# A change to a kernel

A Trainium2 kernel in raw Bass. Each change is traced through the code before it is run; then its result is given, and at the end why.

## The inputs

From the reference program:

~~~python
kernel_name = 'mk_cond_resid_d2_seqx_r4_2562d1'
~~~

The reference program's inputs, by name, type and shape:

~~~text
x: float32 [64, 64, 512]
cond_2048: float32 [64, 512]
L0_cond_W_ih: float32 [512, 1536]
L0_cond_W_hh: float32 [512, 1536]
L0_cond_b_ih: float32 [1536]
L0_cond_b_hh: float32 [1536]
L1_cond_ada_w: float32 [512, 3072]
L1_cond_ada_b: float32 [3072]
L1_cond_qkv_w: float32 [512, 6144]
L1_cond_qkv_b: float32 [6144]
L1_cond_out_w: float32 [2048, 512]
L1_cond_out_b: float32 [512]
L1_cond_ffn_w1: float32 [512, 2048]
L1_cond_ffn_b1: float32 [2048]
L1_cond_ffn_w2: float32 [2048, 512]
L1_cond_ffn_b2: float32 [512]
~~~

## The kernel

This version passes the check below. Parts that the changes do not touch are left out, as marked.

~~~python
from contextlib import ExitStack
import concourse.bass as bass
from concourse import mybir
ALU = mybir.AluOpType
ACT = mybir.ActivationFunctionType
AX = mybir.AxisListType
F32 = mybir.dt.float32
F32R = mybir.dt.float32r
def gru_then_transformer(nc, x, cond, w_ih, w_hh, b_ih, b_hh, ada_w, ada_b, qkv_w, qkv_b,
                         out_w, out_b, ffn_w1, ffn_b1, ffn_w2, ffn_b2, out):
    B, T, D = x.shape
    P = 128
    KC = D // P
    GT = 1024
    kept = ExitStack()
    with kept:
        adaT = kept.enter_context(nc.sbuf_tensor("adaT", [P, 4, KC, B], F32))
        ident = kept.enter_context(nc.sbuf_tensor("ident", [P, P], F32))
        columns = kept.enter_context(nc.sbuf_tensor("columns", [P, 88], F32))
        xT = [kept.enter_context(nc.sbuf_tensor(f"xnT_{h}", [P, KC, GT], F32R)) for h in ("hi", "lo")]
        shared = [kept.enter_context(nc.sbuf_tensor(f"shared_{h}", [P, 3 * KC * D], F32R)) for h in ("hi", "lo")]
        res_dram = nc.dram_tensor("res_dram", [B, T, D], F32, kind="Internal").ap()
        gate_dram = nc.dram_tensor("gate_dram", [2, B, D], F32, kind="Internal").ap()
        recurrence(nc, x, cond, w_ih, w_hh, b_ih, b_hh, ada_w, ada_b, qkv_w, qkv_b, ffn_b1, res_dram, gate_dram,
                   adaT, ident, columns, xT, shared)
        transformer(nc, qkv_w, qkv_b, out_w, out_b, ffn_w1, ffn_w2, ffn_b2, res_dram, gate_dram, adaT,
                    ident, columns, xT, shared, out)
def weights_shared(shared):
    parts = [t[:, n:n + 2048].rearrange("p (k n) -> p k n", k=4) for t in shared for n in (0, 2048, 4096)]
    return parts[0:2], parts[2:4], parts[4:6]
def recurrence(nc, x, cond, w_ih, w_hh, b_ih, b_hh, ada_w, ada_b, qkv_w, qkv_b, ffn_b1, res_dram, gate_dram,
               adaT, ident, columns, xT, shared):
    B, T, D = x.shape
    P = 128
    KC = D // P
    G3 = 3 * D
    HD = D // 2
    PAIRS = T // 2
    R, N, Z = range(3)
    COL = {R: 0, N: 2 * D, Z: D}
    ADA_SLOT = {0: 0, 1: 1, 3: 2, 4: 3}
    SEQS = 16
    SLOT = T // 8
    SLOTS = T // SLOT
    EPS = 1e-6
    def slot_at(s, offset):
        j = (s - offset) // SLOT
        return j if (s - offset) % SLOT == 0 and 0 <= j < SLOTS - 1 else None
    ctx = ExitStack()
    with ctx:
        def sb(name, shape, dt=F32):
            return ctx.enter_context(nc.sbuf_tensor(name, shape, dt))
        def ps(name):
            return ctx.enter_context(nc.psum_tensor(name, [P, 512], F32))
        def sem(name):
            return ctx.enter_context(nc.semaphore(name))
        wih_hi, wih_lo = (t[:].rearrange("p (k n) -> p k n", k=KC) for t in shared)
        wq, wk, _ = weights_shared(shared)
        whh = sb("whh", [P, KC, G3])
        raw = sb("raw", [P, 6 * KC * D])
# ... lines 61 to 115 left out
        def wait(eng, s, value):
            if value > 0:
                eng.wait_ge(s, value)
        def fold(c):
            return slice(c * B, (c + 1) * B), slice(c * HD, (c + 1) * HD)
        ps_hT = [t[:, 0:P].rearrange("p (c b) -> p c b", c=2) for t in (ps_hT0, ps_gate[Z])]
        hT_v = hT[:].rearrange("p (c i) m -> p i c m", c=2)
        condT_v = condT[:].rearrange("p (c i) b -> p i c b", c=2)
        def slot_columns(t, j):
            return t[:].rearrange("p k (b t) -> p k t b", t=T)[:, :, j * SLOT:(j + 1) * SLOT, :]
        def slot_rows(a):
            return a[:].rearrange("p (k t b) -> p k t b", k=KC, b=SEQS)
        def qk_chunk(n):
            cols = slice(n % 2 * 256, (n % 2 + 1) * 256)
            first = (0, qkv_w.shape[1] // 3)[n // 2] + n % 2 * 256
            return (qkv_w[:, first:first + 256].rearrange("(k p) n -> p k n", p=P),
                    *(w[:, :, cols] for w in (wq, wk)[n // 2]))
        block = ctx.enter_context(nc.Block())
        @block.sync
        def _(sp):
            def load_res(p, d):
                for c in range(2):
                    parts, cols = fold(c)
                    sp.dma_start(x_res[d][parts, :], x[:, 2 * p + d, cols]).then_inc(s_xres[d], 16)
            def load_pair(p):
                for e in range(2):
                    sp.dma_start(x_pair[p % 2][e * B:(e + 1) * B, :], x[:, 2 * p + e, :]).then_inc(s_xpair[p % 2], 16)
            def load_slot(j, steps):
                for d in range(2):
                    sp.wait_ge(s_store[d], 32 * (j * SLOT + steps) // 2)
                wait(sp, s_ln_xn, j)
                for i in range(steps):
                    sp.dma_start(ln_x[i * SEQS:(i + 1) * SEQS, :], res_dram[0:SEQS, j * SLOT + i, :]).then_inc(s_ln_in, 16)
# ... lines 149 to 155 left out
            for c in range(2 * KC):
# ... lines 157 to 162 left out
                sp.dma_start(to[:, k], w[k * P:(k + 1) * P, :]).then_inc(s[k], 16)
                for tile, b, g, half in biases[3 * (c - 3):3 * (c - 2)] if c >= 3 else []:
                    first = COL[g] + half * HD
                    sp.dma_start(tile[fold(half)[0], :], b[first:first + HD].partition_broadcast(B))\
                        .then_inc(s_bias_in, 16)
            for first, rows, b in ((0, 24, ada_b), (24, 48, qkv_b), (72, 16, ffn_b1)):
                sp.dma_start(bias_rows[first:first + rows, :], b.rearrange("(r p) -> r p", p=P)).then_inc(s_rows, 16)
            for d in range(2):
                load_res(0, d)
# ... lines 172 to 174 left out
            for s in range(T):
# ... lines 176 to 180 left out
                if p + 1 < PAIRS:
                    load_res(p + 1, d)
                if d == 0 and p + 2 < PAIRS:
                    sp.wait_ge(s_xtr, p + 1)
                    load_pair(p + 2)
# ... lines 186 to 209 left out
        def _(pool):
# ... lines 211 to 220 left out
            def scale_of(j):
                pool.wait_ge(s_ln_mv, j + 1)
                nc.gpsimd.tensor_tensor(veps[:], mv[:, 1:2], eps[:], ALU.add).then_inc(s_ln_veps, 1)
                nc.gpsimd.tensor_tensor(less_mean[:], mv[:, 0:1], minus[:], ALU.mult).then_inc(s_ln_mean, 1)
                pool.wait_ge(s_ln_veps, j + 1)
                wait(pool, s_ln_xn, j)
                nc.gpsimd.tensor_tensor(rstd[:], veps[:], mhalf[:], ALU.pow).then_inc(s_ln_rstd, 1)
                pool.wait_ge(s_ln_rstd, j + 1)
                pool.wait_ge(s_ln_mean, j + 1)
                nc.gpsimd.tensor_tensor(shift_by[:], less_mean[:], rstd[:], ALU.mult).then_inc(s_ln_shift, 1)
            def add_bias(g, s):
                p, d = s // 2, s % 2
                pool.wait_ge(s_gi_raw[g], p + 1)
                gi = gi_r[p % 2][d] if g == R else (gi_n if g == N else gi_z)[d]
                bias = {R: bias_r, N: bias_n, Z: bias_z}[g]
                nc.gpsimd.tensor_tensor(gi[:], gi[:], bias[:], ALU.add).then_inc(s_gi[g], 1)
            def add_res(s):
                p, d = s // 2, s % 2
                pool.wait_ge(s_h, s + 1)
                pool.wait_ge(s_xres[d], 32 * (p + 1))
                wait(pool, s_store[d], 32 * p)
                nc.gpsimd.tensor_tensor(xh[d][:], x_res[d][:], h[d][:], ALU.add).then_inc(s_xh, 1)
# ... lines 243 to 245 left out
            for s in range(T):
# ... lines 247 to 256 left out
                add_bias(Z, s)
                if s % 2 == 1 and s + 1 < T:
                    pool.wait_ge(s_gi[Z], s + 1)
                    add_bias(R, s + 1)
# ... lines 261 to 268 left out
        def _(act):
            def take_hT(n):
                act.wait_ge(s_htr, 2 * n + 1)
                nc.scalar.copy(hT_v[:, 0], ps_hT[0]).then_inc(s_hT[0], 1)
            def take_xT():
                nc.scalar.copy(xT_hi[:], ps_xT[:].rearrange("p (k b) -> p k b", k=KC)).then_inc(s_xT_hi, 1)
            def take_gi(g, p):
                act.wait_ge(s_gi_mm, 3 * p + g + 1)
                for d in range(2):
                    half = slice(d * B, (d + 1) * B)
                    gi = gi_r[p % 2][d] if g == R else (gi_n if g == N else gi_z)[d]
                    for c in range(2):
                        last = nc.scalar.copy(gi[fold(c)[0], :], ps_gi[g][half, fold(c)[1]])
                last.then_inc(s_gi_raw[g], 1)
            act.wait_ge(s_xtr, 1)
# ... lines 284 to 292 left out
            def take_slot(j):
                act.wait_ge(s_ln_aff, j + 1)
                nc.scalar.copy(slot_columns(xT[0], j), slot_rows(ln_t)).then_inc(s_ln_hi, 1)
            def scale_slot(j):
                act.wait_ge(s_ln_shift, j + 1)
                wait(act, s_ln_T, j)
                nc.scalar.activation(ln_xn[:], ln_x[:], ACT.Identity, bias=shift_by[:], scale=rstd[:]).then_inc(s_ln_xn, 1)
# ... lines 300 to 332 left out
        def _(dve):
            def take_hT(n):
                dve.wait_ge(s_htr, 2 * n + 2)
                nc.vector.tensor_copy(hT_v[:, 1], ps_hT[1]).then_inc(s_hT[1], 1)
            def take_xT_lo():
                nc.vector.tensor_tensor(xT_lo[:], ps_xT[:].rearrange("p (k b) -> p k b", k=KC),
                                        xT_hi[:].bitcast(F32), ALU.subtract).then_inc(s_xT_lo, 1)
            def take_ada(i):
                nc.vector.scalar_tensor_tensor(
                    out=adaT[:, ADA_SLOT[i]], in0=ps_ada[i][:, 0:KC * B].rearrange("p (k b) -> p k b", k=KC),
                    scalar=float(i in (1, 4)), in1=adab_col[:, i, :].unsqueeze(2).broadcast_to([P, KC, B]),
                    op0=ALU.add, op1=ALU.add).then_inc(s_ada, 1)
            def moments(j):
                dve.wait_ge(s_ln_in, 16 * (SLOT * (j + 1) + (2 if j == SLOTS - 1 else 0)))
                nc.vector.bn_stats(stat[:], ln_x[:]).then_inc(s_ln_moments, 1)
                dve.wait_ge(s_ln_moments, j + 1)
                dve.nop(nofuse=True)
                wait(dve, s_ln_shift, j)
                nc.vector.bn_aggr(mv[:], stat[:]).then_inc(s_ln_mv, 1)
            def ada_term(i):
                return adaT[:, i, :, 0:SEQS].unsqueeze(2).broadcast_to([P, KC, SLOT, SEQS])
            def slot_factor(j):
                dve.wait_ge(s_ln_T, j + 1)
                wait(dve, s_ln_lo, j)
                nc.vector.tensor_tensor(slot_rows(ln_t), slot_rows(ps_xT), ada_term(1), ALU.mult).then_inc(s_ln_scaled, 1)
            def slot_shift(j):
                dve.wait_ge(s_ln_scaled, j + 1)
                nc.vector.tensor_tensor(slot_rows(ln_t), slot_rows(ln_t), ada_term(0), ALU.add).then_inc(s_ln_aff, 1)
            def slot_low(j):
                dve.wait_ge(s_ln_hi, j + 1)
                nc.vector.tensor_tensor(slot_columns(xT[1], j), slot_rows(ln_t), slot_columns(xT[0], j).bitcast(F32),
                                        ALU.subtract).then_inc(s_ln_lo, 1)
            def lower_qk(n):
                _, hi, lo = qk_chunk(n)
                dve.wait_ge(s_qk_hi, n + 1)
                nc.vector.tensor_tensor(lo, raw_qk[n].rearrange("p (k n) -> p k n", k=KC), hi.bitcast(F32), ALU.subtract)\
                    .then_inc(s_qk_lo, 1)
# ... lines 370 to 379 left out
            for s in range(T):
# ... lines 381 to 386 left out
                if j is not None:
                    moments(j)
                if d == 0 and p + 1 < PAIRS:
                    dve.wait_ge(s_xT_hi, p + 2)
                    take_xT_lo()
# ... lines 392 to 444 left out
            slot_low(SLOTS - 1)
        @block.tensor
        def _(pe):
            def turn_h(d):
                for i, to in enumerate((ps_hT0, ps_gate[Z])):
                    nc.tensor.transpose(to[:, 0:P], h[d][:, i * P:(i + 1) * P], ident[:]).then_inc(s_htr, 1)
            def turn_x(p):
                pe.wait_ge(s_xpair[p % 2], 32 * (p // 2 + 1))
                for k in range(KC):
                    last = nc.tensor.transpose(ps_xT[:, k * P:(k + 1) * P], x_pair[p % 2][:, k * P:(k + 1) * P], ident[:])
                last.then_inc(s_xtr, 1)
            def project_x(g, ks):
                for k in ks:
                    for n, (a, w) in enumerate(((xT_hi, wih_hi), (xT_hi, wih_lo), (xT_lo, wih_hi))):
                        last = nc.tensor.matmul(ps_gi[g][:], a[:, k, :], w[:, k, COL[g]:COL[g] + D],
                                                start=(k == 0 and n == 0), stop=(k == KC - 1 and n == 2))
                if ks[-1] == KC - 1:
                    last.then_inc(s_gi_mm, 1)
            def project_slice(g, k):
                for c in range(2):
                    first = COL[g] + c * HD
                    last = nc.tensor.matmul(ps_gate[g][fold(c)[0], 0:HD], hT[:, k, :], whh[:, k, first:first + HD],
                                            start=(k == 0), stop=(k == KC - 1))
                return last
            def project_h(g, s):
                for k in (0, 2, 1, 3):
                    if g == R and k < 2:
                        pe.wait_ge(s_hT[k], s + 1)
                    if g == N and k == 0 and s == 2:
                        pe.wait_ge(s_cols, 1)
                    last = project_slice(g, k)
                last.then_inc(s_gate, 1)
            def first_gates():
                pe.wait_ge(s_hT[0], 1)
                pe.wait_ge(s_hT[1], 1)
                pe.wait_ge(s_condT, 2)
                for k in range(KC):
                    pe.wait_ge(s_whh[k], 16)
                    for g in (R, N, Z):
                        last = project_slice(g, k)
                        if k == KC - 1:
                            last.then_inc(s_gate, 1)
            def project_cond(i):
                pe.wait_ge(s_ada_raw[i], 16)
                for c in range(KC):
                    for k in range(KC):
                        for half in range(2):
                            at = c * P + half * B
                            last = nc.tensor.matmul(ps_ada[i][half * B:(half + 1) * B, c * B:(c + 1) * B],
                                                    ada_raw[:, i, k, at:at + B], condT[:, k, :],
                                                    start=(k == 0), stop=(k == KC - 1))
                last.then_inc(s_ada_mm, 1)
            def project_gates(ks):
                for k in ks:
                    for n, i in enumerate((2, 5)):
                        last = nc.tensor.matmul(ps_ada[i][n * B:(n + 1) * B, :], condT[:, k, :], ada_raw[:, i, k, :],
                                                start=(k == 0), stop=(k == KC - 1))
                if ks[-1] == KC - 1:
                    last.then_inc(s_ada_mm, 1)
            def turn_slot(j):
                pe.wait_ge(s_ln_xn, j + 1)
                for k in range(KC):
                    last = nc.tensor.transpose(ps_xT[:, k * P:(k + 1) * P], ln_xn[:, k * P:(k + 1) * P], ident[:])
                last.then_inc(s_ln_T, 1)
            pe.wait_ge(s_ident, 1)
# ... lines 510 to 519 left out
            for s in range(T):
                p, d = s // 2, s % 2
                last = p == PAIRS - 1
                if d == 0 and not last:
                    pe.wait_ge(s_xT_lo, p + 1)
                    if s in (8, 10):
# ... lines 526 to 535 left out
                if s == 1:
                    pe.wait_ge(s_hn, 2)
                    pe.wait_ge(s_rows, 48)
                    nc.tensor.transpose(ps_gate[N][:, 0:88], bias_rows[:], ident[0:88, 0:88]).then_inc(s_rowsT, 1)
                if s in (7, 9):
                    pe.wait_ge(s_xT_lo, p + 2)
# ... lines 542 to 561 left out
                if s + 1 < T:
                    pe.wait_ge(s_h, s + 1)
                    turn_h(d)
                if not last and d == 0:
                    pe.wait_ge(s_gi_raw[N], p + 1)
                    project_x(N, [0, 1])
# ... lines 568 to 573 left out
def transformer(nc, qkv_w, qkv_b, out_w, out_b, ffn_w1, ffn_w2, ffn_b2, res_dram, gate_dram, adaT,
                ident, columns, xT, shared, out):
    B, T, D = res_dram.shape
    P = 128
    KC = D // P
    H, DH = 16, 128
    HQ = 4
    QUADS = H // HQ
    GT = 1024
    HALF = GT // 2
    GROUPS = B * T // GT
    TILES = GT // P
    PAIRS = TILES // 2
    INNER = H * DH
    W = HQ * P
    SCALE = float(DH) ** -0.5
    EPS = 1e-6
    RAW = 3
    BANKS = 3
    FIN = 4
    LATE = TILES // 2
    VISITS = (0, 1, 2, 3, 2)
    HALVES = ((0, 0), (0, 1), (1, 0), (1, 1), (2, 0), (3, 0), (3, 1), (4, 1))
    BLOCKS = [(v, 2 * hf + mm) for v, hf in HALVES for mm in range(2)]
    QUARTERS = ((0, 0), (1, 0), (0, 1), (1, 1), (2, 0), (2, 1), (3, 0), (3, 1))
    rows = res_dram.rearrange("b t d -> (b t) d")
    out_rows = out.rearrange("b t d -> (b t) d")
    ORDER = ("gate", "norm", "scale", "shift", "lturn", "halve")
    def ln_slots(g, which, tiles):
        stages = [([[("gate", g, which, t)]] if which == 2 else []) +
                  [[("norm", g, which, t)], [("scale", g, which, t)],
                   [("lturn", g, which, t), ("shift", g, which, t)], [("halve", g, which, t)]] for t in tiles]
        slots = [[] for _ in range(len(tiles) + len(stages[0]) - 1)]
        for i, tile in enumerate(stages):
            for n, stage in enumerate(tile):
                slots[i + n] += stage
        return [sorted(x, key=lambda st: -ORDER.index(st[0])) for x in slots]
    def mix(units, *sides):
        sides = [list(s) for s in sides]
        for n, u in enumerate(units):
            yield u
            for s in sides:
                if s:
                    yield from s.pop(0)
        for s in sides:
            for slot in s:
                yield from slot
    def split(g, name, *parts):
        return [[("split", g, name, p)] for p in parts]
    def attention(g):
        prev = None
        for i, (v, hf) in enumerate(HALVES):
            new = i == 0 or HALVES[i - 1][0] != v
            for mm in range(2):
# ... lines 628 to 636 left out
                if prev:
                    yield ("lower", g, *prev)
                yield ("soft", g, v, m)
                side, late = [], []
                if new and mm == 0 and v and ahead:
                    side = [[]] + split(g, ("V", v), 0, 1)
                elif new and mm == 1:
                    side = split(g, ("O", v), 0, 1)
                if mm == 1 and i + 2 < len(HALVES) and HALVES[i + 2][0] != HALVES[i + 1][0]:
                    late = split(g, ("Q", HALVES[i + 2][0]), 0) + split(g, ("K", HALVES[i + 2][0]), 0)
                if mm == 0 and i + 1 < len(HALVES) and HALVES[i + 1][0] != v:
                    late = split(g, ("Q", HALVES[i + 1][0]), 1) + split(g, ("K", HALVES[i + 1][0]), 1)
                if i == 6 and mm == 1:
                    late = [[]] * 3 + split(g, ("V", 4), 0, 1)
                if i == 7:
# ... lines 652 to 657 left out
                else:
# ... lines 659 to 662 left out
                    yield from mix(outs, late)
                if new and i + 1 < len(HALVES) and mm == 1 and HALVES[i + 1][0] != v:
                    yield ("bv", g, HALVES[i + 1][0])
                elif not new and mm == 1 and i + 1 < len(HALVES):
                    yield ("bv", g, HALVES[i + 1][0])
                prev = (v, m)
        yield from [("gate", g, 2, 4), ("gate", g, 2, 5), ("pv", g, *prev), ("lower", g, *prev)]
    def ffn(g):
        last_group = g == GROUPS - 1
        def fp(f, hf):
            return [("Fp", g, f, hf, m) for m in range(HQ)]
        def fo(f, hf):
            return [("Fo", g, f, hf, i) for i in range(HQ)]
        def ln(t, *what):
            return [(w, g, 2, t) for w in what]
        def pairs(a, b):
            return [u for pair in zip(a, b) for u in pair]
# ... lines 680 to 699 left out
        yield from mix(pairs(fp(3, 1), fo(3, 0)), [x for slot in ln1[1:5] for x in (slot, [])], side)
# ... lines 701 to 707 left out
        side = split(g + 1, ("K", 0), 0) + split(g + 1, ("Q", 0), 1) + split(g + 1, ("K", 0), 1)
        yield from mix(fo(3, 1), ln1[5:], side)
        yield from first_projections(g + 1)
        for i in range(HQ):
            yield ("fin", g, LATE + i)
    def first_projections(g):
        yield from mix([("P", g, 0, j) for j in range(8)], ln_slots(g, 1, [4, 5, 6, 7]) if g else [],
                       [[]] * 3 + split(g, ("V", 0), 0) + [[]] + split(g, ("V", 0), 1))
        yield ("bv", g, 0)
    def all_steps():
        yield from first_projections(0)
        for g in range(GROUPS):
            yield from attention(g)
            yield from ffn(g)
    steps = list(all_steps())
    UNITS = ("P", "V", "O", "Fp", "Fo")
    place = {}
    taken = {"ACT": [], "DVE": []}
    def count_steps():
        seen = {}
        by_act = by_dve = 0
        for st in steps:
            kind = "unit" if st[0] in UNITS else st[0]
            place[st] = seen.get(kind, 0)
            seen[kind] = place[st] + 1
            if kind == "unit":
                by_act += st[0] in ("P", "Fp")
                by_dve += st[0] in ("V", "O", "Fo")
                taken["ACT"].append(by_act)
                taken["DVE"].append(by_dve)
    count_steps()
    unit_steps = [st for st in steps if st[0] in UNITS]
    ln_steps = [st for st in steps if st[0] == "norm"]
    ln2_place = {st: n for n, st in enumerate(st for st in ln_steps if st[2] == 2)}
    fp_place = {st: n for n, st in enumerate(st for st in unit_steps if st[0] == "Fp")}
    split_steps = [st for st in steps if st[0] == "split"]
    def ln_n(st):
        return place[("norm", *st[1:])]
    def ln2_n(g, t):
        return ln2_place[("norm", g, 2, t)]
    def half_visit(v, m):
        return HALVES.index((v, m // 2))
    def last_visit(t):
        return 3 if t < LATE else 4
    def last_tile(v):
        return LATE - 1 if v == 2 else TILES - 1
    def done(*unit):
        return place[unit] + 1
    ctx = ExitStack()
    with ctx:
        def sb(name, shape, dt=F32):
            return ctx.enter_context(nc.sbuf_tensor(name, shape, dt))
        def ps(name):
            return ctx.enter_context(nc.psum_tensor(name, [P, 512], F32))
        def sem(name):
            return ctx.enter_context(nc.semaphore(name))
        y = sb("y", [P, TILES, D])
        wq, wk, wv = weights_shared(shared)
        wo = [sb(f"wo_{h}", [P, KC, W], F32R) for h in ("hi", "lo")]
        raw = [sb(f"raw{i}", [P, 2 * W]) for i in range(RAW)]
        qT = [sb(f"qT{i}", [P, HQ, HALF]) for i in range(2)]
        kT = [sb(f"kT{i}", [P, HQ, HALF]) for i in range(2)]
        at = [sb(f"at_{h}", [P, 4, W], F32R) for h in ("hi", "lo")]
        v_sb = [sb(f"v{i}", [P, W]) for i in range(2)]
        soft = sb("soft", [P, 512])
        pT = sb("pT", [P, 512])
        row_max, row_sum, row_rec = (sb(n, [P, 8]) for n in ("row_max", "row_sum", "row_rec"))
        xr = [sb(f"xr{i}", [P, D]) for i in range(2)]
        gt = [sb(f"gt{i}", [P, D]) for i in range(2)]
        xn = [sb(f"xn{i}", [P, D]) for i in range(2)]
        tmp = sb("tmp", [P, D])
        stat, mv = sb("stat", [P, 6]), [sb(f"mv{i}", [P, 2]) for i in range(2)]
        eps, mhalf, minus, veps, less_mean = (sb(n, [P, 1]) for n in ("eps", "mhalf", "minus", "veps", "less_mean"))
        rstd, shift_by = ([sb(f"{n}{i}", [P, 1]) for i in range(2)] for n in ("rstd", "shift_by"))
        qkvb, f1b = columns[:, 24:24 + 3 * H], columns[:, 24 + 3 * H:24 + 4 * H]
        bv, ob, b2 = (sb(n, [P, D])[:] for n in ("bv", "ob", "b2"))
        F1_IN, F2_IN = (wq, wo, wv, wq), (wv, wq, wo, wv)
        ps_u = [ps(f"ps_u{i}") for i in range(BANKS)]
        ps_s, ps_pt, ps_ln = ps("ps_s"), ps("ps_pt"), ps("ps_ln")
        ps_pv = [ps(f"ps_pv{i}") for i in range(2)]
        s_unit, s_act_took, s_dve_took = sem("s_unit"), sem("s_act_took"), sem("s_dve_took")
        s_raw = [sem(f"s_raw{i}") for i in range(RAW)]
        s_w_hi, s_w_lo = sem("s_w_hi"), sem("s_w_lo")
        s_score, s_turned, s_head = sem("s_score"), sem("s_turned"), sem("s_head")
        s_max, s_less, s_exp, s_sum, s_rec, s_prob = (sem(f"s_{n}") for n in ("max", "less", "exp", "sum", "rec", "prob"))
        s_pT, s_at_hi, s_at_lo = sem("s_pT"), sem("s_at_hi"), sem("s_at_lo")
        s_hid_lo = sem("s_hid_lo")
        s_xr, s_gt = [sem(f"s_xr{i}") for i in range(2)], [sem(f"s_gt{i}") for i in range(2)]
        s_moments, s_mv, s_veps, s_less_mean, s_rstd, s_shift_by, s_xn = (
            sem(f"s_{n}") for n in ("moments", "mv", "veps", "less_mean", "rstd", "shift_by", "xn"))
        s_lnT, s_scaled, s_aff, s_xhi, s_xlo = (sem(f"s_{n}") for n in ("lnT", "scaled", "aff", "xhi", "xlo"))
        s_added, s_gated, s_x2, s_twice = sem("s_added"), sem("s_gated"), sem("s_x2"), sem("s_twice")
        s_kept = [sem(f"s_kept{i}") for i in range(2)]
        s_sum_here, s_gate_here = [sem(f"s_sum_here{i}") for i in range(FIN)], [sem(f"s_gate_here{i}") for i in range(FIN)]
        s_end_gated, s_end, s_stored = sem("s_end_gated"), sem("s_end"), sem("s_stored")
        s_const, s_bv, s_fill = sem("s_const"), sem("s_bv"), sem("s_fill")
        def wait(eng, s, value):
            if value > 0:
                eng.wait_ge(s, value)
        def wait_bank(eng, st):
            n = place[st] - BANKS
            if n < 0:
                return
            if unit_steps[n][0] in ("P", "Fp"):
                eng.wait_ge(s_act_took, taken["ACT"][n])
            else:
                eng.wait_ge(s_dve_took, taken["DVE"][n])
        def bank(st):
            return ps_u[place[st] % BANKS]
        def chunk(name, part):
            what, i = name
            cols = slice(part * 2 * P, (part + 1) * 2 * P)
            ks = slice(part * 2, part * 2 + 2)
            if what in ("Q", "K", "F1"):
                if what != "F1":
                    i = VISITS[i]
                w, at_col = {"Q": (qkv_w, i * W), "K": (qkv_w, INNER + i * W), "F1": (ffn_w1, i * W)}[what]
                src = w[:, at_col + part * 2 * P:at_col + (part + 1) * 2 * P].rearrange("(k p) n -> p k n", p=P)
                dst = F1_IN[i] if what == "F1" else wk if what == "K" else wq
                return src, [d[:, :, cols] for d in dst], KC
            if what == "V":
                w = qkv_w[:, 2 * INNER + VISITS[i] * W:2 * INNER + (VISITS[i] + 1) * W]
            elif what == "O":
                w = out_w[VISITS[i] * W:(VISITS[i] + 1) * W, :]
            else:
                w = ffn_w2[i * W:(i + 1) * W, :]
            dst = F2_IN[i] if what == "F2" else wv if what == "V" else wo
            return w.rearrange("(k p) n -> p k n", p=P)[:, ks, :], [d[:, ks, :] for d in dst], 2
        def region_read(g, name, part):
            what, i = name
            if what in ("Q", "K"):
                if i > 0:
                    return done("P", g, HALVES.index((i - 1, last_tile(i - 1) // LATE)), 4 * part + 3)
                if g == 0:
                    return 0
                return done("Fp", g - 1, 3, 1, 2 * part + 1) if what == "Q" else done("Fo", g - 1, 3, 0, HQ - 1)
            if what == "V":
                if i > 0:
                    return done("V", g, i - 1, last_tile(i - 1))
                return done("Fo", g - 1, 3, 1, HQ - 1) if g else 0
            if what == "O":
                if i > 0:
                    return done("O", g, i - 1, last_tile(i - 1))
                return done("Fo", g - 1, 2, 1, HQ - 1) if g else 0
            if what == "F1":
                return (done("P", g, len(HALVES) - 1, 4 * part + 3), done("O", g, len(VISITS) - 1, TILES - 1),
                        done("Fo", g, 0, 1, HQ - 1), done("Fo", g, 1, 1, HQ - 1))[i]
            return (done("V", g, len(VISITS) - 1, TILES - 1), done("Fp", g, 0, 1, HQ - 1),
                    done("Fp", g, 1, 1, HQ - 1), done("Fp", g, 2, 1, HQ - 1))[i]
        def chunk_ready(g, name, part):
            return place[("split", g, name, part)] + 1
        def ln_columns(t):
            return slice(t * P, (t + 1) * P)
        def hid(f, hf):
            return (wk, at)[QUARTERS.index((f, hf)) % 2]
        def score_cols(i, c, s):
            return ((i * 2 + c) * 2 + s) * T
        block = ctx.enter_context(nc.Block())
        @block.sync
        def _(sp):
            def load_chunk(n):
                _, g, name, part = split_steps[n]
                src, _, k = chunk(name, part)
                wait(sp, s_w_lo, n - RAW + 1)
                sp.dma_start(raw[n % RAW][:].rearrange("p (k n) -> p k n", k=k), src).then_inc(s_raw[n % RAW], 16)
            def load_gate(dst, which, g, t, s):
                for i in range(2):
                    row = gate_dram[which, 2 * (g * TILES + t) + i, :]
                    sp.dma_start(dst[i * T:(i + 1) * T, :], row.partition_broadcast(T)).then_inc(s, 16)
            def load_ln(n):
                _, g, which, t = ln_steps[n]
                b = n % 2
                if n >= 2:
# ... lines 881 to 883 left out
                    else:
                        sp.wait_ge(s_kept[b], 16 * kept_before(n))
                sp.dma_start(xr[b][:], rows[(g * TILES + t) * P:(g * TILES + t + 1) * P, :]).then_inc(s_xr[b], 16)
                if which == 2:
                    n2 = ln2_n(g, t)
                    wait(sp, s_gated, n2 - 1)
                    load_gate(gt[n2 % 2][:], 0, g, t, s_gt[n2 % 2])
            def kept_before(n):
                return sum(1 for m in range(n % 2, n, 2) if ln_steps[m][2] == 2)
            def load_fin(g, t):
                n = g * TILES + t
                for st in range(2):
                    sp.wait_ge(s_kept[st], 16 * ((g + 1) * LATE))
                sp.dma_start(qT[1][:, t % FIN, :], rows[n * P:(n + 1) * P, :]).then_inc(s_sum_here[t % FIN], 16)
                load_gate(kT[1][:, t % FIN, :], 1, g, t, s_gate_here[t % FIN])
            load_ln(0)
# ... lines 900 to 904 left out
            for st in steps:
                what, g = st[0], st[1]
                if what == "split" and place[st] + RAW < len(split_steps):
                    load_chunk(place[st] + RAW)
                elif what == "bv":
                    v = st[2]
                    q = VISITS[v]
                    if g or v:
                        before = ("V", g, v - 1, last_tile(v - 1)) if v else ("V", g - 1, len(VISITS) - 1, TILES - 1)
                        sp.wait_ge(s_dve_took, taken["DVE"][place[before]])
                    sp.dma_start(bv, qkv_b[2 * INNER + q * W:2 * INNER + (q + 1) * W].partition_broadcast(P))\
                        .then_inc(s_bv, 16)
                elif what == "scale":
                    n = ln_n(st)
                    if st[2] == 2:
                        t = st[3]
                        sp.wait_ge(s_twice, ln2_n(g, t) + 1)
                        sp.dma_start(rows[(g * TILES + t) * P:(g * TILES + t + 1) * P, :], xr[n % 2][:])\
                            .then_inc(s_kept[n % 2], 16)
                    if n + 2 < len(ln_steps):
# ... lines 925 to 984 left out
        def _(act):
            for st in steps:
                what, g = st[0], st[1]
                if what == "split":
# ... lines 989 to 991 left out
                    act.wait_ge(s_raw[n % RAW], 16 * (n // RAW + 1))
                    wait(act, s_unit, region_read(g, name, part))
                    nc.scalar.copy(dst[0], raw[n % RAW][:].rearrange("p (k n) -> p k n", k=k)).then_inc(s_w_hi, 1)
                elif what == "P":
                    _, _, i, j = st
                    q, w, hd = VISITS[HALVES[i][0]], j // 2 % 2, 2 * (j // 4) + j % 2
                    act.wait_ge(s_unit, place[st] + 1)
                    if j == 0:
                        if i >= 2:
                            act.wait_ge(s_score, place[("score", g, *BLOCKS[2 * i - 3])] + 1)
                        elif g and i == 0:
                            act.wait_ge(s_score, place[("score", g - 1, *BLOCKS[-3])] + 1)
                        elif g:
                            act.wait_ge(s_end, g * TILES)
                    nc.scalar.activation((qT, kT)[w][i % 2][:, hd, :], bank(st)[:], ACT.Identity,
                                         bias=qkvb[:, w * H + q * HQ + hd:w * H + q * HQ + hd + 1]).then_inc(s_act_took, 1)
                elif what == "Fp":
                    _, _, f, hf, m = st
                    n = fp_place[st]
                    order = QUARTERS.index((f, hf))
                    act.wait_ge(s_unit, place[st] + 1)
                    wait(act, s_hid_lo, n - 1)
                    if m == 0:
                        if order < 2:
                            act.wait_ge(s_head, place[("pv", g, *BLOCKS[-1])] + 1)
                            act.wait_ge(s_unit, (done("P", g, len(HALVES) - 1, 7),
                                                 done("O", g, len(VISITS) - 1, TILES - 1))[order])
                        else:
                            act.wait_ge(s_unit, done("Fo", g, *QUARTERS[order - 2], HQ - 1))
                    bias = f1b[:, f * HQ + m:f * HQ + m + 1]
                    nc.scalar.activation(v_sb[n % 2][:], bank(st)[:], ACT.Gelu, bias=bias)
                    nc.scalar.activation(hid(f, hf)[0][:, m, :], bank(st)[:], ACT.Gelu, bias=bias).then_inc(s_act_took, 1)
                elif what == "soft":
                    n = place[st]
                    act.wait_ge(s_less, n + 1)
                    nc.scalar.activation(soft[:], soft[:], ACT.Exp, scale=SCALE).then_inc(s_exp, 1)
                elif what == "turn":
# ... lines 1029 to 1031 left out
                    nc.scalar.copy(pT[:], ps_pt[:]).then_inc(s_pT, 1)
                elif what == "lower":
                    _, _, q, m = st
                    n = place[st]
                    act.wait_ge(s_head, n + 1)
                    b = BLOCKS.index((q, m))
                    if b >= 2:
                        act.wait_ge(s_unit, done("O", g, BLOCKS[b - 2][0], 2 * BLOCKS[b - 2][1] + 1))
                    elif g:
                        act.wait_ge(s_unit, done("Fo", g - 1, 3, 1, HQ - 1))
                    for s in range(2):
                        to = at[0][:, 2 * (m % 2):2 * (m % 2) + 2, :].rearrange("p i (h s t) -> p (i h) s t", s=2, t=T)
# ... lines 1044 to 1052 left out
                elif what == "halve":
# ... lines 1054 to 1057 left out
                    if which == 2:
                        act.wait_ge(s_unit, max(done("V", g, v, t), done("P", g, HALVES.index((v, hf)), 7)))
                    elif g:
                        act.wait_ge(s_unit, done("Fp", g - 1, 3, hf, HQ - 1))
                    nc.scalar.copy(xT[0][:, :, ln_columns(t)], tmp[:].rearrange("p (k t) -> p k t", k=KC)).then_inc(s_xhi, 1)
        @block.vector
        def _(dve):
            for st in steps:
# ... lines 1066 to 1073 left out
                elif what == "V":
                    _, _, q, t = st
                    dve.wait_ge(s_unit, place[st] + 1)
                    if t % 2 == 0:
                        wait(dve, s_head, place[("score", g, q, t // 2)])
                    if place[st] == min(place[("V", g, q, i)] for i in (0, LATE) if ("V", g, q, i) in place):
                        dve.wait_ge(s_bv, 16 * (len(VISITS) * g + q + 1))
                    nc.vector.tensor_tensor(v_sb[t % 2][:], bank(st)[:], bv, ALU.add).then_inc(s_dve_took, 1)
                elif what == "score":
                    n = place[st]
# ... lines 1084 to 1090 left out
                elif what == "soft":
# ... lines 1092 to 1096 left out
                    nc.vector.reciprocal(row_rec[:], row_sum[:]).then_inc(s_rec, 1)
                    dve.wait_ge(s_rec, n + 1)
                    nc.vector.tensor_tensor(probs, probs, row_rec[:].unsqueeze(2).broadcast_to([P, 8, T]), ALU.mult)\
                        .then_inc(s_prob, 1)
                elif what == "lower":
                    _, _, q, m = st
                    n = place[st]
                    hi, lo = (a[:, 2 * (m % 2):2 * (m % 2) + 2, :].rearrange("p i (h s t) -> p (i h) s t", s=2, t=T) for a in at)
                    for s in range(2):
                        dve.wait_ge(s_at_hi, 2 * n + s + 1)
                        nc.vector.tensor_tensor(lo[:, :, s, :], ps_pv[s][:].rearrange("p (x t) -> p x t", t=T),
                                                hi[:, :, s, :].bitcast(F32), ALU.subtract).then_inc(s_at_lo, 1)
                elif what in ("O", "Fo"):
                    if what == "O":
                        _, _, q, t = st
                        first, bias = q == 0, ob
                    else:
                        _, _, f, hf, i = st
                        t = LATE * hf + i
                        first, bias = f == 0, b2
                    dve.wait_ge(s_unit, place[st] + 1)
                    if what == "O" and first:
                        if g == 0 and t == 0:
                            dve.wait_ge(s_const, 32)
                        elif g and t == 0:
                            dve.wait_ge(s_stored, 16 * TILES * g)
                    if what == "Fo" and first:
                        dve.wait_ge(s_twice, ln2_n(g, t) + 1)
                        dve.wait_ge(s_xn, place[("norm", g, 2, t)] + 1)
                    done_y = nc.vector.tensor_tensor(y[:, t, :], bank(st)[:], bias if first else y[:, t, :], ALU.add)
                    done_y.then_inc(s_dve_took, 1)
                elif what == "Fp":
                    _, _, f, hf, m = st
                    n = fp_place[st]
                    dve.wait_ge(s_act_took, taken["ACT"][place[st]])
                    nc.vector.tensor_tensor(hid(f, hf)[1][:, m, :], v_sb[n % 2][:], hid(f, hf)[0][:, m, :].bitcast(F32),
                                            ALU.subtract).then_inc(s_hid_lo, 1)
                elif what == "norm":
                    _, _, which, t = st
                    n = place[st]
                    if which == 1:
                        dve.wait_ge(s_xr[n % 2], 16 * (n // 2 + 1))
                        src = xr[n % 2][:]
                    else:
                        src = y[:, t, :]
                        dve.wait_ge(s_x2, ln2_n(g, t) + 1)
                    wait(dve, s_mv, n)
                    nc.vector.bn_stats(stat[:], src).then_inc(s_moments, 1)
                    dve.wait_ge(s_moments, n + 1)
                    dve.nop(nofuse=True)
                    wait(dve, s_shift_by, n - 1)
                    nc.vector.bn_aggr(mv[n % 2][:], stat[:]).then_inc(s_mv, 1)
                elif what == "shift":
                    _, _, which, t = st
                    n = ln_n(st)
                    two = 2 * (which - 1)
                    at_b = slice(2 * (g * TILES + t), 2 * (g * TILES + t) + 2)
                    dve.wait_ge(s_lnT, n + 1)
                    wait(dve, s_xlo, n)
                    t4, p4 = (a[:].rearrange("p (k b t) -> p k b t", k=KC, b=2) for a in (tmp, ps_ln))
                    factor, term = (adaT[:, two + i, :, at_b].unsqueeze(3).broadcast_to([P, KC, 2, T]) for i in (1, 0))
                    nc.vector.tensor_tensor(t4, p4, factor, ALU.mult).then_inc(s_scaled, 1)
                    dve.wait_ge(s_scaled, n + 1)
                    nc.vector.tensor_tensor(t4, t4, term, ALU.add).then_inc(s_aff, 1)
                elif what == "halve":
                    t = st[3]
                    n = ln_n(st)
                    dve.wait_ge(s_xhi, n + 1)
                    nc.vector.tensor_tensor(xT[1][:, :, ln_columns(t)], tmp[:].rearrange("p (k t) -> p k t", k=KC),
                                            xT[0][:, :, ln_columns(t)].bitcast(F32), ALU.subtract).then_inc(s_xlo, 1)
        @block.tensor
        def _(pe):
            def product(st, a, w, ready=None):
                for k in range(KC):
                    if ready:
                        ready(k)
                    for i, (ha, hw) in enumerate(((0, 0), (0, 1), (1, 0))):
                        last = nc.tensor.matmul(bank(st)[:], a(ha, k), w(hw, k), start=(k == 0 and i == 0),
                                                stop=(k == KC - 1 and i == 2))
                last.then_inc(s_unit, 1)
            for st in steps:
                what, g = st[0], st[1]
                if what in UNITS:
                    wait_bank(pe, st)
                if what == "P":
                    _, _, i, j = st
                    (v, hf), w, hd = HALVES[i], j // 2 % 2, 2 * (j // 4) + j % 2
                    cols = slice(hf * HALF, (hf + 1) * HALF)
                    if hd % 2 == 0 and (g or v):
                        pe.wait_ge(s_w_lo, chunk_ready(g, ("QK"[w], v), hd // 2))
                    if g and i < 2 and j == 0:
                        pe.wait_ge(s_xlo, place[("norm", g, 1, LATE * hf + LATE - 1)] + 1)
                    weights = (wq, wk)[w]
                    product(st, lambda h, k: weights[h][:, k, hd * P:(hd + 1) * P], lambda h, k: xT[h][:, k, cols])
                elif what == "Fp":
                    _, _, f, hf, m = st
                    cols = slice(hf * HALF, (hf + 1) * HALF)
                    if hf == 0 and m % 2 == 0:
                        pe.wait_ge(s_w_lo, chunk_ready(g, ("F1", f), m // 2))
                    if f == 0 and m == 0:
                        pe.wait_ge(s_xlo, place[("norm", g, 2, LATE * hf + LATE - 1)] + 1)
                    w1 = F1_IN[f]
                    product(st, lambda h, k: w1[h][:, k, m * P:(m + 1) * P], lambda h, k: xT[h][:, k, cols])
                elif what == "V":
                    _, _, q, t = st
                    if t % LATE == 0:
                        pe.wait_ge(s_w_lo, chunk_ready(g, ("V", q), 1))
                    product(st, lambda h, k: xT[h][:, k, t * P:(t + 1) * P], lambda h, k: wv[h][:, k, :])
                elif what == "O":
                    _, _, q, t = st
                    if t % LATE == 0:
                        pe.wait_ge(s_w_lo, chunk_ready(g, ("O", q), 1))
                    if t % 2 == 0:
                        pe.wait_ge(s_at_lo, 2 * place[("lower", g, q, t // 2)] + 2)
                    product(st, lambda h, k: at[h][:, t % 4, k * P:(k + 1) * P], lambda h, k: wo[h][:, k, :])
                elif what == "Fo":
                    _, _, f, hf, i = st
                    if hf == 0 and i == 0:
                        pe.wait_ge(s_w_lo, chunk_ready(g, ("F2", f), 1))
                    w2, hidden = F2_IN[f], hid(f, hf)
                    def hidden_ready(k):
                        pe.wait_ge(s_hid_lo, fp_place[("Fp", g, f, hf, k)] + 1)
                    product(st, lambda h, k: hidden[h][:, k, i * P:(i + 1) * P], lambda h, k: w2[h][:, k, :],
                            hidden_ready if i == 0 else None)
                elif what == "score":
                    _, _, q, m = st
                    n = place[st]
                    i_half = half_visit(q, m)
                    q_half, k_half = qT[i_half % 2], kT[i_half % 2]
                    pe.wait_ge(s_act_took, taken["ACT"][place[("P", g, i_half, 7)]])
                    wait(pe, s_less, n)
                    for i in range(2):
                        for c in range(2):
                            for s in range(2):
                                tok = ((m % 2) * 2 + i) * P + s * T
                                col = score_cols(i, c, s)
                                for e in range(2):
                                    last = nc.tensor.matmul(ps_s[e * T:(e + 1) * T, col:col + T],
                                                            q_half[:, 2 * c + e, tok:tok + T],
                                                            k_half[:, 2 * c + e, tok:tok + T], start=True, stop=True)
                    last.then_inc(s_score, 1)
                elif what == "turn":
                    n = place[st]
                    pe.wait_ge(s_prob, n + 1)
                    wait(pe, s_pT, n)
                    for x in range(4):
                        last = nc.tensor.transpose(ps_pt[:, x * P:(x + 1) * P], soft[:, x * P:(x + 1) * P], ident[:])
                    last.then_inc(s_turned, 1)
                elif what == "pv":
                    _, _, q, m = st
                    n = place[st]
                    pe.wait_ge(s_pT, n + 1)
                    pe.wait_ge(s_dve_took, taken["DVE"][place[("V", g, q, 2 * m + 1)]])
                    wait(pe, s_at_lo, 2 * n)
                    for i in range(2):
                        for hd in range(HQ):
                            c, e = hd // 2, hd % 2
                            x = (i * 2 + c) * P + e * T
                            to = slice((i * HQ + hd) * T, (i * HQ + hd + 1) * T)
                            for half in range(2):
                                d = hd * P + half * T
                                for s in range(2):
                                    keys = slice(s * T, (s + 1) * T)
                                    last = nc.tensor.matmul(ps_pv[s][half * T:(half + 1) * T, to],
                                                            v_sb[i][keys, d:d + T], pT[keys, x:x + T],
                                                            start=True, stop=True)
                    last.then_inc(s_head, 1)
                elif what == "lturn":
# ... lines 1265 to 1267 left out
                    for k in range(KC):
                        last = nc.tensor.transpose(ps_ln[:, k * P:(k + 1) * P], xn[n % 2][:, k * P:(k + 1) * P], ident[:])
                    last.then_inc(s_lnT, 1)
_INS = ['x', 'cond_2048', 'L0_cond_W_ih', 'L0_cond_W_hh', 'L0_cond_b_ih', 'L0_cond_b_hh', 'L1_cond_ada_w',
        'L1_cond_ada_b', 'L1_cond_qkv_w', 'L1_cond_qkv_b', 'L1_cond_out_w', 'L1_cond_out_b', 'L1_cond_ffn_w1',
        'L1_cond_ffn_b1', 'L1_cond_ffn_w2', 'L1_cond_ffn_b2']
_OUTS = [((64, 64, 512), 'float32')]
def kernel(**inputs):
# ... lines 1276 to 1281 left out
    for name in _INS:
        a = _np.ascontiguousarray(inputs[name])
        arrays[f"in_{name}_dram"] = a
        args.append(nc.dram_tensor(f"in_{name}_dram", a.shape, _mybir.dt.from_np(a.dtype), kind="ExternalInput").ap())
    for i, (shape, dtype) in enumerate(_OUTS):
        dt = _mybir.dt.from_np(_np.dtype(dtype))
        args.append(nc.dram_tensor(f"out_{i}_dram", shape, dt, kind="ExternalOutput").ap())
# ... lines 1289 to 1292 left out
~~~

## The check

Each version is built for the chip and then run in the instruction-level simulator with its race detector on. The run must end, and the outputs must be finite and agree with the reference within bounds. A version can fail by a data race, a semaphore race, a deadlock, NaN or inf, wrong values, a read of memory that it has not written, or a refusal by the build. The simulator fills memory that was never written with NaN and refuses most reads of bytes that still belong to an earlier tile. The race detector takes semaphore waits and drains, with what follows from them, as order. Queue order serves between TensorE's matmuls and transposes, except in the row-tile case below; on another engine it does not order a compute instruction's write after an earlier compute instruction's read, whatever the distance. It also counts as data races, when nothing orders them, two engines on one PSUM bank and 32-partition quadrant, reads included; two matmuls from different row tiles of one tiling mode into one bank and quadrant; and two Pool instructions in which different Q7 cores both read or both write the same 16 partitions, the cores being counted from each operand's start partition. A wait on an engine's compute instruction covers its earlier compute instructions. Most reads of SBUF or PSUM bytes last written under another tensor's name are refused, padding included.

## Change 1, to the kernel above

~~~diff
--- before.py
+++ after.py
@@ -785,6 +785,7 @@
         ps_u = [ps(f"ps_u{i}") for i in range(BANKS)]
         ps_s, ps_pt, ps_ln = ps("ps_s"), ps("ps_pt"), ps("ps_ln")
         ps_pv = [ps(f"ps_pv{i}") for i in range(2)]
+        s_lower = sem("s_lower")
         s_unit, s_act_took, s_dve_took = sem("s_unit"), sem("s_act_took"), sem("s_dve_took")
         s_raw = [sem(f"s_raw{i}") for i in range(RAW)]
         s_w_hi, s_w_lo = sem("s_w_hi"), sem("s_w_lo")
@@ -1174,8 +1175,32 @@
                         last = nc.tensor.matmul(bank(st)[:], a(ha, k), w(hw, k), start=(k == 0 and i == 0),
                                                 stop=(k == KC - 1 and i == 2))
                 last.then_inc(s_unit, 1)
+            def half_product(j, n, half):
+                w, hd = j // 2 % 2, 2 * (j // 4) + j % 2
+                k, i = n // 3, n % 3
+                rows, (ha, hw) = slice(half * T, (half + 1) * T), ((0, 0), (0, 1), (1, 0))[i]
+                return nc.tensor.matmul(bank(("P", 0, 0, j))[:], (wq, wk)[w][ha][rows, k, hd * P:(hd + 1) * P],
+                                        xT[hw][rows, k, 0:HALF], start=(n == 0 and half == 0),
+                                        stop=(n == 11 and half == 1))
+            for j in range(10):
+                if j < 8:
+                    wait_bank(pe, ("P", 0, 0, j))
+                for n in range(12):
+                    if j < 8:
+                        lower = half_product(j, n, 0)
+                        if n == 11:
+                            lower.then_inc(s_lower, 1)
+                    before = 12 * (j - 1) + n - 3
+                    if 0 <= before < 96:
+                        if before % 12 == 0:
+                            pe.wait_ge(s_lower, before // 12 + 1)
+                        last = half_product(before // 12, before % 12, 1)
+                        if before % 12 == 11:
+                            last.then_inc(s_unit, 1)
             for st in steps:
                 what, g = st[0], st[1]
+                if what == "P" and g == 0 and st[2] == 0:
+                    continue
                 if what in UNITS:
                     wait_bank(pe, st)
                 if what == "P":
~~~

### Trace

1. Hunks in order.
 - Hunk 1 adds one semaphore, `s_lower`, in the transformer.
 - Hunk 2 adds `half_product`, which uses 64 rows (T = 64) of `wq`/`wk` and of `xT`, and writes all 128 partitions by 512 columns of `ps_u[place % 3]`.
 - Hunk 2 also adds a prologue over j = 0..9, n = 0..11. It issues lower halves (`s_lower`) and upper halves (`s_unit`) of the eight units ("P",0,0,j).
 - Its last lines skip those eight units in the step loop.

2. `s_lower`: the transformer's list holds about 56 semaphores, against the 256 on the core, of which some are reserved, and the recurrence's own live in another `ExitStack`. No printed transformer name collides with it. `rows` inside `half_product` is a local that shadows the DRAM view only there. No SBUF or PSUM is added.

3. Arithmetic of a unit. The old `product` multiplied `weights[ha][:, k]` by `xT[hw][:, k, cols]` over k = 0..3 and the pairs (0,0), (0,1), (1,0).
 - The new code takes k = n // 3 and the pair n % 3, so n = 0..11 gives the same twelve terms, each split into rows 0-63 and 64-127.
 - `w = j // 2 % 2` and `hd = 2 * (j // 4) + j % 2` are the old formulas.
 - `HALVES[0]` is (0, 0), so the columns are 0:HALF, as written.
 The sum is the same apart from rounding order.

4. Does every term get issued? `before = 12*(j-1)+n-3`.
 - First trips: j = 0 gives -15..-4, none; j = 1, n = 3 gives 0.
 - Middle: j = 4 gives 33..44, that is unit 2's last three terms and unit 3's first nine.
 - Last: j = 8 gives 81..92, and j = 9, n = 0..2 gives 93..95; n = 3 and up gives 96 or more, none.
 All 96 upper halves appear once, and the lower halves appear for j < 8.

5. Accumulation flags. `start` is set only at n == 0, half 0, so each unit clears its bank once; the output is 128 partitions, so all four quadrants are cleared. Could another unit's start land in that bank before unit j's upper halves finish? At most three consecutive units are in progress, in banks j % 3, so a neighbour's clear touches another bank. The Trainium skill's PSUM page limits the clear to the one 2 KiB bank containing the output. The upper halves therefore add onto set bits.

6. Row tiles in one bank. Rows 0-63 and 64-127 are different row tiles, and the Trainium skill's PSUM page warns that two such writes into one bank collide unless software synchronises them.
 - Unit 0: its lower halves occupy j = 0, n = 0..11, and the last one increments `s_lower` to 1. The first upper half is at j = 1, n = 3, behind `pe.wait_ge(s_lower, before // 12 + 1)`, that is 1.
 - Unit 3: lower halves at j = 3, upper halves from j = 4, n = 3 behind 4.
 - Unit 7: upper halves from j = 8, n = 3 behind 8.
 Lower halves within one unit share a row tile, so queue order serves. The lower-to-upper direction is closed by the wait.

7. The other direction: upper halves of unit j-3, then lower halves of unit j in the same bank. `wait_bank(pe, ("P", 0, 0, j))` waits `s_act_took` for place j-3. ACT increments it only after `act.wait_ge(s_unit, place[st] + 1)`, and `s_unit` rises on the last upper half. For unit 3 this is `s_act_took` >= 1, after unit 0's upper n = 11. That orders the writes and also ACT's read before the bank is overwritten.

8. Which matmuls really overlap? At j = 4, n = 0..2: lower of unit 4 (bank 1) beside upper of unit 2 (bank 2). At n = 3..11: lower of unit 4 (bank 1) beside upper of unit 3 (bank 0). ACT may be reading unit 2's bank 2 by then, and bank 2 is next written by unit 5 behind `wait_bank`. No two parties share a bank unordered.

9. Deadlock. At j = 3 PE waits for ACT on unit 0, whose last upper half was issued at j = 2, n = 2 (before = 11). At j = 7 it waits for unit 4, finished at j = 6, n = 2. The `s_lower` wait at n = 3 follows the twelfth lower half issued one trip earlier. ACT's own first steps interleave split V chunks with P. Their `region_read` for g = 0, i = 0 returns 0, and the copies depend on DMA and earlier splits, not on PE beyond these units.

10. Semaphore values. `s_lower` has one incrementing engine, and the j+1 increment (at n = 11) is issued after the wait for j (at n = 3), so a wait matches one increment. `s_unit` rises 1..8 in unit order, as `place` gives 0..7. Does its increment on an upper half cover the lower halves as well? PE passed the `s_lower` wait for that unit first, so their completion is included.

11. Hoisting above `for st in steps`. `first_projections(0)` mixes P only with `split` steps, since its layer norm slots are empty for g = 0, and ends in `bv`. None of these is a PE step, so no PE work was jumped. The old P branch took no weight wait when g and v are 0 and no `s_xlo` wait when g is 0, so no wait is lost. `wq`, `wk` and `xT` are passed in from the recurrence, written through `qk_chunk`, `slot_columns` and its DVE `lower_qk`/`slot_low`, before this second Block. The names are the shared tensors' own, so the bytes belong to them.

12. The skip test `what == "P" and g == 0 and st[2] == 0` matches i = 0 only; ("P", 0, 1, j) and later still run. Unit 8 takes bank 2 behind `wait_bank` on unit 5, so the full-array matmul is ordered after the half ones.

13. Operand legality: both operands start at partition 0 or 64, both have 64 rows, dtypes are F32R on both sides, and the output is 512 fp32 in one bank. The Trainium skill's TensorE page describes small-K slices at such start partitions as row groups; `pv` already forms 64-row slices in F32. A special rule for F32R row tiles is not stated, and remains the only unknown.

14. Weighing: no fault follows from any step. The riskiest access is the first upper half of each unit, writing the bank its lower halves wrote from another row tile; `pe.wait_ge(s_lower, before // 12 + 1)` closes it, and `wait_bank` closes the reuse. The forecast is a pass.

Verdict before the run: it passes the check (chance of passing: 85 in 100).

### Result

The version passed the check. It also gave the right result on a Trainium2 chip.

## Why change 1 passed

A near version failed with a data race:

~~~text
PsumBankConflict: PSUM bank conflict (core 0): PE WRITE(ps_u0) and the earlier PE WRITE(ps_u0) both use PSUM bank 0, partitions 0-31, and nothing orders them: the earlier instruction is PE instruction #3125 and engine PE is only synchronized with PE instructions through #3113. PSUM collision: two Tensor Engine matmuls from different row tiles (stationary operands at SBUF partitions 0 and 64, tiling mode 64x128) write the same PSUM bank quadrant (partitions 0-127 and 0-127) without ordering. The PE array runs different row tiles of one tiling mode concurrently; on trn2 this is NRT error 1004 (PSUM_COLLISION) at 4 or more fp32 columns per matmul and silently wrong sums at 1-2 columns.
[cut]
~~~

From that version to this one:

~~~diff
--- before.py
+++ after.py
@@ -786,4 +786,5 @@
         ps_s, ps_pt, ps_ln = ps("ps_s"), ps("ps_pt"), ps("ps_ln")
         ps_pv = [ps(f"ps_pv{i}") for i in range(2)]
+        s_lower = sem("s_lower")
         s_unit, s_act_took, s_dve_took = sem("s_unit"), sem("s_act_took"), sem("s_dve_took")
         s_raw = [sem(f"s_raw{i}") for i in range(RAW)]
@@ -1187,7 +1188,11 @@
                 for n in range(12):
                     if j < 8:
-                        half_product(j, n, 0)
-                    before = 12 * (j - 1) + n - 1
+                        lower = half_product(j, n, 0)
+                        if n == 11:
+                            lower.then_inc(s_lower, 1)
+                    before = 12 * (j - 1) + n - 3
                     if 0 <= before < 96:
+                        if before % 12 == 0:
+                            pe.wait_ge(s_lower, before // 12 + 1)
                         last = half_product(before // 12, before % 12, 1)
                         if before % 12 == 11:
~~~

The easiest place to break is PSUM. A unit's lower halves (rows 0-63) and upper halves (rows 64-127) are different row tiles writing all of one bank. The rule, from the PSUM skill page and the message, is that such writes need a real order; queue order is not one.

The line that keeps it is `pe.wait_ge(s_lower, before // 12 + 1)`, met by `lower.then_inc(s_lower, 1)` on the unit's twelfth lower half. Unit 0's first upper half, at j = 1, n = 3, waits for 1.

The near version had neither line and used `before = 12 * (j - 1) + n - 1`. Its first upper half, at j = 1, n = 1, had only two lower halves of unit 1 issued between it and unit 0's last lower half. The message reports two PE writes to `ps_u0` from partitions 0 and 64. The earlier one is #3125, with order known only through #3113. That gap of twelve fits unit 0's twelve lower halves, so the pair is likely its last lower half and its first upper half.

The change from `- 1` to `- 3` only adds distance; the wait gives the order. For bank reuse three units later, `wait_bank` orders the new lower halves after ACT's read, which itself waited for `s_unit`.

The trace in hindsight. The forecast was right. Step 6 decided it: it named the two row tiles in one bank and closed the pair with the `s_lower` wait. The near version's message confirms that hazard. Step 7 closed the reverse direction through `wait_bank`.

The recount agrees: `before` is 0 at j = 1, n = 3; 33..44 at j = 4; 81..92 at j = 8; 93..95 at j = 9. Unit 0 ends at j = 2, n = 2, and unit 4 at j = 6, n = 2.

The result settles step 13's doubt about F32R row tiles for these shapes. Step 11's account of who filled `wq`, `wk` and `xT` rested partly on left-out recurrence lines, and step 9's on left-out split lines.

To carry over. When a contraction is split into row tiles of one tiling mode that accumulate in one PSUM bank, check for a semaphore wait or an explicit drain between one row tile's last matmul and the other's first, in both directions. Spacing in the TensorE queue does not replace it.
